# A change to a kernel

A Trainium2 kernel in raw Bass. Each change is traced through the code before it is run; then its result is given, and at the end why.

## The inputs

From the reference program:

~~~python
kernel_name = 'mk_seq_preln_d2_jaxref_r4_89e0f9'
~~~

The reference program's inputs, by name, type and shape:

~~~text
L0_attn_x: float32 [2, 4096, 512]
L0_attn_in_proj_w: float32 [512, 2048]
L0_attn_conv_w: float32 [1024, 1, 4]
L0_attn_conv_b: float32 [1024]
L0_attn_x_proj_w: float32 [1024, 160]
L0_attn_dt_proj_w: float32 [128, 1024]
L0_attn_dt_proj_b: float32 [1024]
L0_attn_out_proj_w: float32 [1024, 512]
L0_attn_A_log: float32 [1024, 16]
L0_attn_D_param: float32 [1024]
L0_ffn_factors: float32 [8, 512, 512]
L0_ffn_bias: float32 [512]
L1_attn_Wq: float32 [512, 512]
L1_attn_Wk: float32 [512, 512]
L1_attn_Wv: float32 [512, 512]
L1_attn_Wo: float32 [512, 512]
L1_attn_rms_w: float32 [512]
L1_ffn_ln_gamma: float32 [512]
L1_ffn_ln_beta: float32 [512]
L1_ffn_spline_bases: float32 [64, 8, 16]
L1_ffn_spline_slopes: float32 [64, 8, 16]
L1_ffn_output_scale: float32 [64]
~~~

## The kernel

This version passes the check below. Parts that the changes do not touch are left out, as marked.

~~~python
import numpy as np
import concourse.bass as bass
from concourse import mybir
from contextlib import ExitStack
F32 = mybir.dt.float32
F32R = mybir.dt.float32r
BF16 = mybir.dt.bfloat16
I32 = mybir.dt.int32
ALU = mybir.AluOpType
ACT = mybir.ActivationFunctionType
AX = mybir.AxisListType
P = 128
T = 512
# ... lines 14 to 17 left out
def wait(eng, sem, value):
    if not isinstance(value, int) or value > 0:
        eng.wait_ge(sem, value)
class Ring:
    def __init__(self, order, full, taken):
        self.order, self.full, self.taken = order, full, taken
        self.at = {use: q for q, (use, _) in enumerate(order)}
        self.per = {e: sum(1 for _, x in order if x == e) for e in taken}
    def bank(self, use):
        return self.at[use] % 2
    def filled(self, use, period):
# ... lines 29 to 37 left out
        sem, value = self.emptied(self.order[q + len(self.order)][0], period)
        return sem, value - self.per[self.order[q + len(self.order)][1]]
def mamba_block(nc, x, in_w, chan, xproj_w, dt_w, out_w, eye, tokmask, x1):
    BATCH, SEQ, HID = x.shape
    INTER = in_w.shape[1] // 2
    NSTATE = (xproj_w.shape[1] - dt_w.shape[0]) // 2
    RANK = dt_w.shape[0]
    KB = HID // P
    G = INTER // P
# ... lines 47 to 49 left out
    UP = 2 * NQ
    SP_ = RANK + 2 * NSTATE
# ... lines 52 to 54 left out
    TB = 4
# ... lines 56 to 59 left out
    with ctx:
        def sb(name, shape, dt=F32):
            return ctx.enter_context(nc.sbuf_tensor(name, shape, dt))
        def ps(name, shape):
            return ctx.enter_context(nc.psum_tensor(name, shape, F32))
        def sem(name):
            return ctx.enter_context(nc.semaphore(name))
        w_in = sb("w_in", [P, KB, 2 * INTER])
        w_xp = sb("w_xp", [P, G, SP_])
        w_dt = sb("w_dt", [P, INTER])
        w_out = sb("w_out", [P, G, HID])
        ch = sb("ch", [P, G, 7 + NSTATE])
        ident = sb("ident", [P, P])
        skip_w = sb("skip_w", [P, G, 64])
# ... lines 74 to 76 left out
        dts = sb("dts", [P, 2, T])
        xnT = sb("xnT", [P, KB, T])
        hid = [sb(f"hid{i}", [P, T + 3]) for i in range(2)]
        hist = sb("hist", [P, BATCH, G, 3])
        u = [sb(f"u{i}", [P, G, T]) for i in range(2)]
        gate = sb("gate", [P, G, T])
# ... lines 83 to 103 left out
        Y = [ps(f"Y{r}", [P, T]) for r in range(2)]
        PJ = [ps(f"PJ{i}", [P, T]) for i in range(2)]
# ... lines 106 to 110 left out
        conv_done, u_ready, gate_ready = sem("conv_done"), sem("u_ready"), sem("gate_ready")
# ... lines 112 to 114 left out
        bc_stored, sp_steps, pe_steps = sem("bc_stored"), sem("sp_steps"), sem("pe_steps")
# ... lines 116 to 119 left out
        z_ready, sum_done, y_ready = sem("z_ready"), sem("sum_done"), sem("y_ready")
        res_loaded = [sem(f"res_loaded{i}") for i in range(2)]
        x1_ready = sem("x1_ready")
        x1_stored = [sem(f"x1_stored{i}") for i in range(2)]
# ... lines 124 to 126 left out
        def uses(name, *which):
            return [((name, j), "dve" if name == "out" else "act") for j in which]
        two = (0, 1)
# ... lines 130 to 158 stand in the diff
        def periods(eng, body):
            for b in range(BATCH):
                body(0, b, b, b == 0, False)
# ... lines 162 to 167 left out
        def _(sp):
            def held(sem_, value):
                wait(sp, sem_, value)
                sp.sem_inc(sp_steps, 1)
            for cols, loaded in ((slice(0, INTER), w_hid_loaded), (slice(INTER, 2 * INTER), w_loaded)):
                for m in range(KB):
                    sp.dma_start(w_in[:, m, cols], in_w[m * P:(m + 1) * P, cols]).then_inc(loaded, 16)
            sp.dma_start(w_xp[:], xproj_w.rearrange("(g p) n -> p g n", p=P)).then_inc(w_loaded, 16)
# ... lines 176 to 196 left out
            def body(i, b, c, first, last):
                i_prev, b_prev, c_prev = (i, 0, c - 1) if b else (i - 1, 1, c - 1)
                i_next, b_next = (i + 1, 0) if b else (i, 1)
                for k in range(U):
# ... lines 201 to 218 left out
                    if not first:
# ... lines 220 to 227 left out
                        if k == 11:
                            store_x1(i_prev, b_prev, c_prev, 2)
                        if k == 12:
# ... lines 231 to 237 stand in the diff
            for j in range(NT):
                load_res(NI - 1, 1, NCH - 1, j)
                store_x1(NI - 1, 1, NCH - 1, j)
            for j in range(2):
                sp.wait_ge(x1_stored[j], 16 * 2 * NCH)
        @block.gpsimd
        def _(pool):
# ... lines 245 to 248 left out
            def ln_power(c_next, half):
                wait(pool, stats_ready, 2 * c_next + half + 1)
                nc.gpsimd.tensor_tensor(rstd[:], ve[:], minus_half[:, 0:2], ALU.pow).then_inc(rstd_ready, 1)
            def ssm_power(c_next):
                wait(pool, ssq_ready, c_next + 1)
                nc.gpsimd.tensor_tensor(rssm.rearrange("p j n -> p (j n)"), ssq.rearrange("p j n -> p (j n)"),
                                        minus_half[:], ALU.pow).then_inc(rssm_ready, 1)
            def spread_b(c_next, nq):
                pool.wait_ge(ssm_ready, c_next + 1)
# ... lines 258 to 292 left out
        def _(act):
            act.dma_start(xt[:], x_v[0, 0, :, 0:2, :]).then_inc(x_loaded, 16)
            act.dma_start(ch[:], chan).then_inc(small_loaded, 16)
            act.dma_start(ident[:], eye).then_inc(small_loaded, 16)
# ... lines 297 to 302 left out
            for r in range(2):
                rows = slice(64 * r, 64 * r + 64)
# ... lines 305 to 307 left out
            def take(ring_, use, period, out, part=P):
                act.wait_ge(ring_.full, ring_.filled(use, period))
                nc.scalar.copy(out, PJ[ring_.bank(use)][0:part, :]).then_inc(ring_.taken["act"], 1)
            def take_x(ring_, j, period):
                act.wait_ge(ring_.full, ring_.filled(("xT", j), period))
                nc.scalar.copy(xnT[:, :, j * P:(j + 1) * P],
                               PJ[ring_.bank(("xT", j))][:].rearrange("p (k t) -> p k t", k=KB)
                               ).then_inc(ring_.taken["act"], 1)
            def take_hid(ring_, m, period, c_next, slot):
# ... lines 317 to 323 stand in the diff
            def silu_u(c_next, slot, h):
                act.wait_ge(conv_done, c_next * G + (h + 1) * G // 2)
                part = u[slot][:, h * G // 2:(h + 1) * G // 2, :]
                nc.scalar.activation(part, part, ACT.Silu).then_inc(u_ready, 1)
            def square(ring_, n, period):
                act.wait_ge(ring_.full, ring_.filled(("xp", n), period))
                bank = PJ[ring_.bank(("xp", n))][:, 0:2 * SP_].rearrange("p (j n) -> p j n", j=2)
                nc.scalar.activation(ssm_sq[:, 2 * n:2 * n + 2, :], bank, ACT.Square).then_inc(sq_ready, 1)
                nc.scalar.copy(ssm[:, 2 * n:2 * n + 2, :], bank).then_inc(ring_.taken["act"], 1)
            def turned(ring_, period):
                act.wait_ge(ring_.full, ring_.filled(("turn", 0), period))
                nc.scalar.copy(by_block(dtnT[:]), PJ[ring_.bank(("turn", 0))][:].rearrange(
                    "p (b q) -> p b q", b=TB)).then_inc(ring_.taken["act"], 1)
                act.wait_ge(ring_.full, ring_.filled(("turn", 1), period))
                nc.scalar.copy(by_block(cT), PJ[ring_.bank(("turn", 1))][0:NSTATE, :].rearrange(
                    "p (b q) -> p b q", b=TB)).then_inc(ring_.taken["act"], 1)
            def dt_bias(ring_, p, period):
                for gi in range(2):
                    use = (f"dt{p}", gi)
                    act.wait_ge(ring_.full, ring_.filled(use, period))
                    nc.scalar.activation(dt[p % 2][:, gi, :], PJ[ring_.bank(use)][:], ACT.Identity,
                                         bias=ch[:, 2 * p + gi, 6:7]).then_inc(ring_.taken["act"], 1)
# ... lines 346 to 370 left out
            def body(i, b, c, first, last):
                nc.scalar.preload_act_table_set(EXP_LN_SET)
                def late(k):
                    if k in GATE_AT:
                        m = GATE_AT[k]
                        if m >= 6:
                            wait(act, y_ready, c * G)
                            take_gate(steady, m, c)
                        elif not last:
                            wait(act, y_ready, c * G + 2 * (m // 2) + 2)
                            take_gate(steady, m, c)
                        else:
                            act.drain().then_inc(steady.taken["act"], 1)
                    if k in HID_AT:
                        if last:
# ... lines 386 to 406 stand in the diff
                    if k == K_TURN and not last:
                        turned(steady, c)
                def long_piece(k):
                    if k in (5, 8):
                        half = slice(0, G // 2) if k == 5 else slice(G // 2, G)
                        nc.scalar.activation(gate[:, half, :], gate[:, half, :], ACT.Silu).then_inc(gate_ready, 1)
# ... lines 413 to 419 left out
                for k in range(U):
                    p, nq, gi = k // UP, k % UP // 2, k % 2
                    for n in range(4):
                        if k % UP == 0 and n == 0:
                            wait(act, dt_ready, PAIRS * c + p + 1)
                        wait(act, scan_done, 4 * (c * U + k) + n - 1)
                        nc.scalar.activation(DA[n % 2][:], dt[p % 2][:, gi, :], ACT.Exp,
                                             scale=ch[:, 2 * p + gi, 7 + 4 * nq + n:8 + 4 * nq + n]).then_inc(da_ready, 1)
                        if n == 1:
                            late(k - 1)
                        if n == 2:
                            early(k)
                    long_piece(k - 1)
            periods(act, body)
        @block.vector
        def _(dve):
            def ln_stats(c_next, half):
                wait(dve, x_loaded, 16 * (2 * c_next + half + 1))
# ... lines 438 to 443 left out
                nc.vector.tensor_scalar(ve[:], mv[:, :, 1], 1.0, LN_EPS, ALU.mult, ALU.add).then_inc(stats_ready, 1)
            def ln_apply(c_next, half):
                wait(dve, rstd_ready, 2 * c_next + half + 1)
                for j in range(2):
                    last_ = nc.vector.tensor_scalar(xt[:, j, :], xt[:, j, :], mv[:, j, 0:1], rstd[:, j:j + 1],
# ... lines 449 to 455 stand in the diff
                dve.drain()
                dve.wait_ge(s_, v)
                nc.vector.tensor_copy(hist[:, b_next, m, :], h_[:, T:T + 3])
# ... lines 459 to 466 stand in the diff
                nc.vector.tensor_reduce(ssq[:, :, 0], ssm_sq[:, :, 0:RANK], AX.X, ALU.add)
                nc.vector.tensor_reduce(ssq[:, :, 1:3], ssm_sq[:, :, RANK:].rearrange("p j (q n) -> p j q n", q=2),
                                        AX.X, ALU.add)
                dve.drain()
                nc.vector.tensor_scalar(ssq[:, :, 0], ssq[:, :, 0], 1.0 / RANK, SSM_EPS, ALU.mult, ALU.add)
                nc.vector.tensor_scalar(ssq[:, :, 1:3], ssq[:, :, 1:3], 1.0 / NSTATE, SSM_EPS, ALU.mult, ALU.add)
                dve.drain().then_inc(ssq_ready, 1)
            def ssm_norm(ring_, period, c_next):
                wait(dve, rssm_ready, c_next + 1)
# ... lines 476 to 484 left out
            def dt_floor(ring_, p, period):
                s_, v = ring_.emptied((f"dt{p}", 1), period)
                dve.wait_ge(s_, v)
                nc.vector.tensor_scalar_min(dts[:], dt[p % 2][:], 30.0).then_inc(dt_min, 1)
            def dt_max(p, n):
                dve.wait_ge(dt_log, n + 1)
                nc.vector.tensor_tensor(dt[p % 2][:], dt[p % 2][:], dts[:], ALU.max).then_inc(dt_ready, 1)
# ... lines 492 to 498 stand in the diff
                wait(dve, res_loaded[j % 2], 16 * (c_prev * 2 + j // 2 + 1))
                nc.vector.tensor_tensor(res[:, j % 2, :], PJ[ring_.bank(("out", j))][:], res[:, j % 2, :], ALU.add
                                        ).then_inc(x1_ready, 1)
                dve.wait_ge(x1_ready, c_prev * NT + j + 1)
                dve.sem_inc(ring_.taken["dve"], 1)
            def y_out(p, c, slot):
                wait(dve, gate_ready, 2 * c + p // 2 + 1)
                dve.wait_ge(sum_done, c * U + UP * (p + 1))
                for r in range(2):
                    nc.vector.tensor_tensor(u[slot][:, 2 * p + r, :], Y[r][:], gate[:, 2 * p + r, :], ALU.mult
                                            ).then_inc(y_ready, 1)
# ... lines 510 to 567 left out
        def _(pe):
            def bank_of(ring_, use, period):
                sem_, value = ring_.before(use, period)
                wait(pe, sem_, value)
                return PJ[ring_.bank(use)]
            def turn_x(ring_, j, period, c_next):
                if j % 2 == 0:
                    wait(pe, xn_ready, 2 * c_next + j // 2 + 1)
                bank = bank_of(ring_, ("xT", j), period)
                for kb in range(KB):
                    last_ = nc.tensor.transpose(bank[:, kb * P:(kb + 1) * P], xt[:, j % 2, kb * P:(kb + 1) * P], ident[:])
                last_.then_inc(ring_.full, 1)
            def project(ring_, use, period, lo):
                bank = bank_of(ring_, use, period)
                for kb in range(KB):
# ... lines 583 to 596 stand in the diff
                for j in range(NT):
                    last_ = nc.tensor.transpose(bank[:, j * P:(j + 1) * P], ssm[:, j, 0:RANK], ident[:])
                last_.then_inc(ring_.full, 1)
                bank = bank_of(ring_, ("turn", 1), period)
                for j in range(NT):
                    last_ = nc.tensor.transpose(bank[0:NSTATE, j * P:(j + 1) * P], ssm[:, j, RANK + NSTATE:], ident[:])
                last_.then_inc(ring_.full, 1)
            def dt_proj(ring_, p, period):
                if p == 0:
                    pe.wait_ge(*ring_.emptied(("turn", 0), period))
                for gi in range(2):
                    bank = bank_of(ring_, (f"dt{p}", gi), period)
                    lo = (2 * p + gi) * P
                    nc.tensor.matmul(bank[:], w_dt[:, lo:lo + P], dtnT[:], start=True, stop=True).then_inc(ring_.full, 1)
            def turn_dtu(ring_, p, n, period):
                wait(pe, dtu_ready, n + 1)
# ... lines 613 to 619 stand in the diff
                    last_ = nc.tensor.matmul(bank[:], u[slot][:, g, j * P:(j + 1) * P], w_out[:, g, :],
                                             start=(g == 0), stop=(g == G - 1))
                return last_
            def b_product(k):
                nq, gi = k % UP // 2, k % 2
                for tb in range(TB):
                    for i in range(4):
                        rows = slice(32 * i, 32 * i + 32)
                        last_ = nc.tensor.matmul(BU[:, i * T:(i + 1) * T].rearrange("p (t b n) -> p b t n", b=TB, n=4)[:, tb], dtuT[rows, gi, tb, :],
                                                 spread[rows, nq, tb].rearrange("p t n -> p (t n)"),
                                                 start=True, stop=True, tile_position=(32 * i, 0))
                last_.then_inc(dbu_ready, 1)
            def skip_product(p, slot):
# ... lines 633 to 639 stand in the diff
                    for r in range(2):
                        rows = slice(64 * r, 64 * r + 64)
                        for gi in range(2):
                            last_ = nc.tensor.matmul(
                                Y[r][y_rows(r, gi), :], ident[rows, rows], s[(k_even + gi) % SLOTS][rows, n, :],
                                start=False, stop=(n == 3 and k_even % UP == UP - 2),
                                tile_position=(64 * r, y_rows(r, gi).start))
                last_.then_inc(sum_done, 1)
            pe.wait_ge(small_loaded, 48)
            for j in range(NT):
                turn_x(ahead, j, 0, 0)
            pe.wait_ge(ahead.taken["act"], NT)
            pe.wait_ge(w_hid_loaded, 16 * KB)
# ... lines 653 to 660 stand in the diff
                project(ahead, ("gate", m), 0, INTER + m * P)
            turn_dtu(ahead, 0, 0, 0)
            for m in (4, 5):
                project(ahead, ("gate", m), 0, INTER + m * P)
            pe.wait_ge(ahead.taken["act"], ahead.per["act"])
            pe.wait_ge(consts_ready, 2)
            def body(i, b, c, first, last):
                def sums(k):
# ... lines 669 to 672 left out
                    if k_even % UP == 0 and part == 0:
                        wait(pe, y_ready, c * G + 2 * (k_even // UP))
                        pe.sem_inc(pe_steps, 1)
                        skip_product(k_even // UP, b)
                    pe.wait_ge(z_ready, c * 2 * U + 2 * k - 1 if part == 0 else c * 2 * U + 2 * (k - 1))
                    pe.sem_inc(pe_steps, 1)
                    y_sum(k_even, part)
                def passed():
                    pe.drain().then_inc(steady.full, 1)
                def before(k):
# ... lines 683 to 692 stand in the diff
                def main(k):
                    if k in GATE_AT:
                        m = GATE_AT[k]
                        if m >= 6 or not last:
# ... lines 697 to 699 left out
                    if k in OUT_AT:
# ... lines 701 to 704 left out
                        else:
                            pe.wait_ge(y_ready, (c - 1) * G + G // 2 * (part + 1))
                            bank = PJ[steady.bank(("out", j))]
                            if part == 0:
                                bank_of(steady, ("out", j), c)
# ... lines 710 to 717 stand in the diff
                        else:
                            if k == 13:
# ... lines 720 to 726 stand in the diff
                        if p:
                            pe.wait_ge(*steady.emptied((f"tr{p}", 1), c))
                        elif not first:
                            pe.wait_ge(*steady.emptied(("tr0", 1), c - 1))
                    if k < UP and k % 2 == 0:
# ... lines 732 to 745 stand in the diff
                pe.wait_ge(z_ready, NCH * 2 * U - 1 + part)
                y_sum(U - 2, part)
            pe.wait_ge(y_ready, G * NCH)
            for j in range(NT):
                if j >= 2:
                    pe.wait_ge(after.taken["dve"], j - 1)
                for part in range(2):
                    last_ = out_proj(PJ[after.bank(("out", j))], j, part, 1)
                last_.then_inc(after.full, 1)
def blocks_after(nc, x1, w, out):
    BATCH, SEQ, HID = x1.shape
    KB = HID // P
    RANKS = w["factors"].shape[0]
    TILES = BATCH * SEQ // P
    HEADS, HD = 16, 32
    HG = HEADS * HD // P
# ... lines 762 to 765 left out
    RMS_EPS = 1e-5
# ... lines 767 to 770 left out
    with ctx:
        def sb(name, shape, dt=F32):
            return ctx.enter_context(nc.sbuf_tensor(name, shape, dt))
        def sem(name):
            return ctx.enter_context(nc.semaphore(name))
# ... lines 776 to 778 left out
        ident = sb("ident2", [P, P])
        ones = sb("ones", [P, P])
# ... lines 781 to 807 left out
        vv = [sb(f"vv{i}", [P, HID]) for i in range(2)]
        kd = [sb(f"kd{i}", [P, HID]) for i in range(2)]
        qTs = sb("qTs", [P, HG, P])
        qdT = sb("qdT", [P, HG, P])
        kTs = sb("kTs", [P, HG, P])
        scm = sb("scm", [P, 4, HG, P])
        w_part = [x2_all[:], scm[:].rearrange("p r g n -> p r (g n)")]
        w_sum = qk_all[:]
# ... lines 816 to 822 stand in the diff
        rrms = [sb(f"rrms{i}", [P, 1]) for i in range(2)]
        aTs = [sb(f"aTs{i}", [P, KB, P], F32R) for i in range(2)]
        x3 = [sb(f"x3_{i}", [P, HID]) for i in range(2)]
        x3n = [sb(f"x3n{i}", [P, HID]) for i in range(2)]
# ... lines 827 to 839 left out
        ohx = [sb(f"ohx{i}", [P, NTILE + DS]) for i in range(2)]
        ln = {n: (sb(f"st_{n}", [P, 6]), sb(f"mv_{n}", [P, 2]), sb(f"sd_{n}", [P, 1]), sb(f"rd_{n}", [P, 1]))
# ... lines 842 to 848 stand in the diff
        taken = {n: sem(f"taken_{n}") for n, _ in USES}
        def bank(name):
            return banks[AT[name] % 8]
        def num(t):
            return t[1] if t[0] is None else t[0] * 4 + t[1]
# ... lines 854 to 874 left out
        high_ready = {n: sem(f"high_ready_{n}") for n in ("xT", "x2T", "aT")}
        names = ("w_loaded2", "part_loaded0", "part_loaded1", "part_used", "setup_dve", "setup_act", "setup_pool", "setup_pe",
                 "xa_ready", "x1b_ready", "x2_ready", "xb_ready", "rot_parts", "qk_ready", "kd_ready", "qd_ready",
# ... lines 878 to 884 stand in the diff
        ohx_stored = [sem(f"ohx_stored{i}") for i in range(2)]
        var_ready = {n: sem(f"var_ready_{n}") for n in ln}
# ... lines 887 to 898 left out
        def _(sp):
            def held(sem_, value):
                wait(sp, sem_, value)
                sp.sem_inc(sp_steps, 1)
# ... lines 903 to 982 left out
        def _(act):
# ... lines 984 to 994 left out
            nc.scalar.copy(sign_b[:], banks[0][:]).then_inc(S["setup_act"], 1)
            def take(name, a, dst, view=lambda p: p[:]):
                act.wait_ge(filled[name], num(a) + 1)
                nc.scalar.copy(dst, view(bank(name))).then_inc(taken[name], 1)
            def take_high(name, a, parts):
                act.wait_ge(filled[name], num(a) + 1)
                nc.scalar.copy(parts[0][:].rearrange("p k n -> p (k n)"), bank(name)[:]).then_inc(high_ready[name], 1)
            def root(n, a, lag):
                wait(act, var_ready[n], num(a) + 1)
                nc.scalar.activation(ln[n][2][:], ln[n][1][:, 1:2], ACT.Sqrt, bias=LN_EPS).then_inc(sd_ready[n], 1)
            flat = "p (k n) -> p k n"
            def body(t):
                if valid(back(t, 1)):
                    a = back(t, 1)
                    wait(act, filled["ffn"], num(a))
                    take_high("xT", a, xaT)
                if valid(back(t, 2)):
                    a = back(t, 2)
                    wait(act, filled["v"], num(a))
                    take_high("x2T", a, xbT)
                if valid(back(t, 5)):
# ... lines 1016 to 1023 stand in the diff
                    act.wait_ge(filled["qT"], num(a) + 1)
                    nc.scalar.copy(qTs[:].rearrange("p k n -> p (k n)"), bank("qT")[:]).then_inc(qt_copied, 1)
                    take("kT", a, kTs[:].rearrange("p k n -> p (k n)"))
# ... lines 1027 to 1030 left out
                if valid(back(t, 2)):
                    a = back(t, 2)
                    s_ = a[1] % 2
                    wait(act, filled["kT"], num(a) - 1)
# ... lines 1035 to 1037 left out
                    wait(act, filled["at"], num(a) - 1)
# ... lines 1039 to 1041 left out
                if valid(back(t, 5)):
                    a = back(t, 5)
                    wait(act, S["xf_ready"], num(a) + 1)
                    wait(act, S["scored"], num(a) - 1)
# ... lines 1046 to 1060 stand in the diff
            dve.wait_ge(S["w_loaded2"], 16 * 16)
            dve.wait_ge(S["setup_pool"], 1)
            nc.vector.tensor_reduce(smean[:], tab[:, 1, :].rearrange("a (j g) -> a j g", g=GRID), AX.X, ALU.add
# ... lines 1064 to 1098 left out
            def norm(n, a, x_, dst, done):
# ... lines 1100 to 1102 left out
                nc.vector.tensor_scalar(dst, x_, ln[n][1][:, 0:1], ln[n][3][:], ALU.subtract, ALU.mult).then_inc(done, 1)
            def low(name, a, parts):
                dve.wait_ge(high_ready[name], num(a) + 1)
# ... lines 1106 to 1111 stand in the diff
                xs = ohx[s_][:, NTILE:NTILE + DS]
                dve.wait_ge(S["sg_ready"], num(a) + 1)
                nc.vector.tensor_tensor(pr[:], sg[s_][:], sign_b[:], ALU.mult)
# ... lines 1115 to 1151 left out
            def body(t):
                s5, s3, s2, s1, s4 = back(t, 5), back(t, 3), back(t, 2), back(t, 1), back(t, 4)
                if valid(s1):
                    low("xT", s1, xaT)
                if valid(s5):
                    stats("c", x3[s5[1] % 2][:])
# ... lines 1158 to 1164 stand in the diff
                    wait(dve, filled["at"], num(s3))
                    nc.vector.tensor_tensor(qdT[:].rearrange("p k n -> p (k n)"), bank("qT")[:],
                                            q_dec[:].rearrange("p k n -> p (k n)"), ALU.mult).then_inc(taken["qT"], 1)
# ... lines 1168 to 1178 left out
                if valid(t):
                    wait(dve, filled["xT"], num(t) - 1)
# ... lines 1181 to 1186 left out
                    nc.vector.scalar_tensor_tensor(x2[s1[1] % 4][:], bank("ffn")[:], float(RANKS) ** -0.5,
                                                   x1t[s1[1] % 2][:], ALU.mult, ALU.add)
# ... lines 1189 to 1223 left out
                    nc.vector.scalar_tensor_tensor(x3[s_][:], bank("wo")[:], rrms[s_][:], x2[s4[1] % 4][:],
                                                   ALU.mult, ALU.add).then_inc(taken["wo"], 1)
# ... lines 1226 to 1236 left out
        def _(pe):
# ... lines 1238 to 1242 left out
            def free(name, t):
                before = user_before(name, t)
                if before is not None:
                    pe.wait_ge(taken[before[0]], num(before[1]) + 1)
                return bank(name)
            def turn(name, t, src):
                b_ = free(name, t)
                for k in range(KB):
                    last_ = nc.tensor.transpose(b_[:, k * P:(k + 1) * P], src[:, k * P:(k + 1) * P], ident[:])
                last_.then_inc(filled[name], 1)
            def product(name, t, src, n):
                b_ = free(name, t)
# ... lines 1255 to 1259 left out
                last_.then_inc(filled[name], 1)
            def body(t):
                s1, s2, s3, s4 = back(t, 1), back(t, 2), back(t, 3), back(t, 4)
                if valid(s1):
                    pe.wait_ge(S["xa_ready"], num(s1) + 1)
                    turn("xT", t, xa[s1[1] % 2])
                if valid(s2):
# ... lines 1267 to 1274 stand in the diff
                    turn("kT", t, qk[s3[1] % 2][:, 1, :])
                if valid(s1):
                    pe.wait_ge(taken["xT"], num(s1) + 1)
                    product("ffn", t, xaT, "f")
                if valid(s2):
                    pe.wait_ge(taken["x2T"], num(s2) + 1)
                    for name in ("q", "k", "v"):
                        product(name, t, xbT, name)
                if valid(s3):
                    pe.wait_ge(qt_copied, num(s3) + 1)
                    pe.wait_ge(taken["kT"], num(s3) + 1)
                    for r in range(4):
                        free(f"sc{r}", t)
                    for g in range(HG):
                        for r in range(4):
                            rows = slice(HD * r, HD * r + HD)
                            last_ = nc.tensor.matmul(bank(f"sc{r}")[:, g * P:(g + 1) * P], kTs[rows, g, :],
                                                     qTs[rows, g, :], start=True, stop=True,
                                                     tile_position=(HD * r, 0))
# ... lines 1294 to 1300 stand in the diff
                    pe.wait_ge(S["kd_ready"], num(s3) + 1)
                    pe.wait_ge(taken["v"], num(s3) + 1)
                    b_ = free("kvu", t)
                    for g in range(HG):
                        cols = slice(g * P, (g + 1) * P)
                        last_ = nc.tensor.matmul(b_[:, cols], kd[s_][:, cols], vv[s_][:, cols],
                                                 start=(g == 0), stop=(g == HG - 1), skip_group_check=True)
                    last_.then_inc(filled["kvu"], 1)
                    pe.wait_ge(taken["qT"], num(s3) + 1)
                    if s3[0] is not None or s3[1] >= 2:
                        pe.wait_ge(S["kv_ready"], num(s3) - 1)
# ... lines 1312 to 1325 stand in the diff
        finish(nc, out_v, ohx_d, dict(
            R=w_part, od=decay[:].rearrange("p r g n -> p r (g n)"),
            eq=x1t[0][:].rearrange("p (t g) -> p t g", g=GRID), prod=qk_all, banks=banks,
            ident=ident, ones=ones, tab=tab, grid16=grid16, acc=acc,
# ... lines 1330 to 1334 left out
def finish(nc, out_v, ohx_d, buf, NTILE, DS, GRID, TILES):
    N = 4
    R, od, eq, prod, banks = buf["R"], buf["od"], buf["eq"], buf["prod"], buf["banks"]
    oq, ident, ones, tab, grid16 = buf["oq"], buf["ident"], buf["ones"], buf["tab"], buf["grid16"]
    acc, ext_T, ext_diag, ext = buf["acc"], buf["ext_T"], buf["ext_diag"], buf["ext"]
    ohTs, e, rdn, v16, gi, gf, gt, bsel, ssel = (buf[n] for n in (
# ... lines 1341 to 1343 left out
        def sem(name):
            return ctx.enter_context(nc.semaphore(name))
# ... lines 1346 to 1485 left out
def constants():
# ... lines 1487 to 1493 left out
    full = np.where(diff[None] >= 0, r[:, None, None] ** np.maximum(diff, 0)[None], 0.0)
# ... lines 1495 to 1513 left out
def kernel(**inputs):
# ... lines 1515 to 1544 left out
    x1 = nc.dram_tensor("x1", shape, F32, kind="Internal").ap()
# ... lines 1546 to 1551 left out
~~~

## The check

Each version is built for the chip and then run in the instruction-level simulator with its race detector on. The run must end, and the outputs must be finite and agree with the reference within bounds. A version can fail by a data race, a semaphore race, a deadlock, NaN or inf, wrong values, a read of memory that it has not written, or a refusal by the build. The simulator fills memory that was never written with NaN and refuses most reads of bytes that still belong to an earlier tile.

## Change 1, to the kernel above

~~~diff
--- before.py
+++ after.py
@@ -130,29 +130,31 @@
         ahead = ring(uses("xT", 0, 1, 2, 3) + uses("hid", *range(G)) + uses("xp", *two) + uses("turn", *two)
                      + uses("dt0", *two) + uses("gate", 0, 1, 2, 3) + uses("tr0", *two) + uses("gate", 4, 5), "ahead")
         steady = ring(uses("dt1", *two) + uses("out", 0) + uses("gate", 6, 7) + uses("out", 1) + uses("tr1", *two)
-                      + uses("xT", 0, 1) + uses("out", 2, 3) + uses("xT", 2, 3) + uses("dt2", *two)
-                      + uses("hid", 0, 1) + uses("tr2", *two) + uses("hid", 2) + uses("dt3", *two)
-                      + uses("hid", 3, 4, 5, 6, 7) + uses("gate", 0, 1) + uses("tr3", *two) + uses("xp", *two)
-                      + uses("gate", 2, 3) + uses("turn", *two) + uses("dt0", *two) + uses("gate", 4, 5)
-                      + uses("tr0", *two), "steady")
+                      + uses("xT", 0, 1) + uses("out", 2, 3) + uses("dt2", *two) + uses("xT", 2, 3)
+                      + uses("hid", 0, 1) + uses("tr2", *two) + uses("hid", 2, 3, 4, 5) + uses("dt3", *two)
+                      + uses("hid", 6, 7) + uses("gate", 0, 1) + uses("tr3", *two) + uses("xp", *two)
+                      + uses("gate", 2, 3) + uses("turn", *two) + uses("dt0", *two) + uses("gate", 4)
+                      + uses("tr0", *two) + uses("gate", 5), "steady")
         after = ring(uses("out", *range(NT)), "after")
-        GATE_AT = {3: 6, 4: 7, 21: 0, 22: 1, 25: 2, 26: 3, 29: 4, 30: 5}
+        GATE_AT = {3: 6, 4: 7, 21: 0, 22: 1, 26: 2, 27: 3, 30: 4, 31: 5}
         OUT_AT = {1: (0, 0), 2: (0, 1), 5: (1, 0), 6: (1, 1), 8: (2, 0), 9: (2, 1), 10: (3, 0), 11: (3, 1)}
         RES_AT = {3: 0, 6: 1, 10: 2, 11: 3}
         HID_AT = {13 + m: m for m in range(G)}
-        XT_AT = {8: (0, 1), 12: (2, 3)}
-        DT_AT = {0: 1, 12: 2, 16: 3, 28: 0}
-        MIN_AT = {0: 1, 13: 2, 16: 3, 28: 0}
-        LOG_AT = {1: 1, 13: 2, 18: 3, 28: 0}
-        MAX_AT = {3: 1, 14: 2, 22: 3, 30: 0}
-        DTU_AT = {4: 1, 14: 2, 22: 3, 30: 0}
+        XT_AT = {7: (0, 1), 12: (2, 3)}
+        DT_AT = {0: 1, 12: 2, 19: 3, 29: 0}
+        MIN_AT = {0: 1, 12: 2, 19: 3, 29: 0}
+        LOG_AT = {1: 1, 12: 2, 20: 3, 29: 0}
+        MAX_AT = {3: 1, 13: 2, 22: 3, 30: 0}
+        DTU_AT = {4: 1, 13: 2, 22: 3, 30: 0}
         TR_AT = {7: 1, 15: 2, 23: 3, 31: 0}
         Y_AT = {9: 0, 17: 1, 25: 2}
-        XP_AT = {23: 0, 24: 1}
-        K_TURN, K_SUMS, K_NORM = 27, 25, 26
+        XP_AT = {23: (0,), 24: (1, 2), 25: (3,)}
+        K_TURN, K_SUMS, K_NORM = 28, 26, 27
         def y_rows(r, gi):
             at = 64 * (gi if r == 0 else 1 - gi)
             return slice(at, at + 64)
+        def in_time(ap):
+            return ap.rearrange("p (b q) -> p q b", b=TB)
         def by_block(ap):
             return ap.rearrange("p (q b) -> p b q", b=TB)
         block = ctx.enter_context(nc.Block())
@@ -231,7 +233,7 @@
                             store_x1(i_prev, b_prev, c_prev, 3)
                     if k == 9 and not last:
                         load_x(steady, ("xT", 1), c, b_next, i_next, 1)
-                    if k == 28 and not last:
+                    if k == 29 and not last:
                         store_bc(steady, c, 1 - b)
             periods(sp, body)
             sp.wait_ge(bc_stored, 16 * NCH)
@@ -317,7 +319,8 @@
                 wait(act, conv_done, c_next * G + m - 1)
                 act.wait_ge(ring_.full, ring_.filled(("hid", m), period))
                 bank = PJ[ring_.bank(("hid", m))]
-                nc.scalar.activation(u[slot][:, m, :], bank[:], ACT.Identity, bias=ch[:, m, 4:5], scale=ch[:, m, 3:4])
+                nc.scalar.activation(in_time(u[slot][:, m, :]), bank[:].rearrange("p (q b) -> p q b", b=TB), ACT.Identity,
+                                     bias=ch[:, m, 4:5], scale=ch[:, m, 3:4])
                 nc.scalar.copy(hid[m % 2][:, 3:T + 3], bank[:]).then_inc(ring_.taken["act"], 1)
             def take_gate(ring_, m, period):
                 take(ring_, ("gate", m), period, gate[:, m, :])
@@ -386,21 +389,19 @@
                             act.drain().then_inc(steady.taken["act"], 1)
                         else:
                             take_hid(steady, HID_AT[k], c, c + 1, 1 - b)
-                    if k == 12:
-                        dt_bias(steady, 2, c)
-                    if k in XP_AT and not last:
-                        if k == 23:
-                            for q in range(2):
-                                wait(act, x1_stored[q], 32 * c)
-                        square(steady, XP_AT[k], c)
-                def early(k):
                     if k in XT_AT:
                         for j in XT_AT[k]:
                             if last:
                                 act.drain().then_inc(steady.taken["act"], 1)
                             else:
                                 take_x(steady, j, c)
-                    if k in (0, 16) or (k == 28 and not last):
+                    if k in (24, 25) and not last:
+                        if k == 24:
+                            for q in range(2):
+                                wait(act, x1_stored[q], 32 * c)
+                        square(steady, k - 24, c)
+                def early(k):
+                    if k in DT_AT and not (last and DT_AT[k] == 0):
                         dt_bias(steady, DT_AT[k], c)
                     if k in TR_AT and not (last and k == 31):
                         take_dtu(steady, TR_AT[k], c)
@@ -449,7 +450,7 @@
                                                     ALU.subtract, ALU.mult)
                 last_.then_inc(xn_ready, 1)
             def conv(ring_, m, period, b_next, slot):
-                out = u[slot][:, m, :]
+                out = in_time(u[slot][:, m, :])
                 h_ = hid[m % 2]
                 nc.vector.tensor_copy(h_[:, 0:3], hist[:, b_next, m, :])
                 s_, v = ring_.emptied(("hid", m), period)
@@ -459,8 +460,8 @@
                 for tap in range(3):
                     if tap > 0:
                         dve.drain()
-                    last_ = nc.vector.scalar_tensor_tensor(out, h_[:, tap:tap + T], ch[:, m, tap:tap + 1], out,
-                                                           ALU.mult, ALU.add)
+                    last_ = nc.vector.scalar_tensor_tensor(out, h_[:, tap:tap + T].rearrange("p (q b) -> p q b", b=TB),
+                                                           ch[:, m, tap:tap + 1], out, ALU.mult, ALU.add)
                 last_.then_inc(conv_done, 1)
             def ssm_sums(c_next):
                 wait(dve, sq_ready, 2 * (c_next + 1))
@@ -492,7 +493,9 @@
             def dt_times_u(p, n, c_of, slot):
                 dve.wait_ge(u_ready, 2 * (c_of + 1))
                 dve.wait_ge(dt_ready, n + 1)
-                nc.vector.tensor_tensor(dts[:], dt[p % 2][:], u[slot][:, 2 * p:2 * p + 2, :], ALU.mult
+                nc.vector.tensor_tensor(dts[:].rearrange("p g (b q) -> p g b q", b=TB),
+                                        dt[p % 2][:].rearrange("p g (q b) -> p g b q", b=TB),
+                                        u[slot][:, 2 * p:2 * p + 2, :].rearrange("p g (b q) -> p g b q", b=TB), ALU.mult
                                         ).then_inc(dtu_ready, 1)
             def add_res(ring_, j, period, c_prev):
                 dve.wait_ge(ring_.full, ring_.filled(("out", j), period))
@@ -583,14 +586,17 @@
                     last_ = nc.tensor.matmul(bank[:], w_in[:, kb, lo:lo + P], xnT[:, kb, :],
                                              start=(kb == 0), stop=(kb == KB - 1))
                 last_.then_inc(ring_.full, 1)
-            def x_proj(ring_, n, period, c_next, slot):
-                wait(pe, u_ready, 2 * (c_next + 1))
-                bank = bank_of(ring_, ("xp", n), period)
-                for j in range(2):
-                    for g in range(G):
-                        last_ = nc.tensor.matmul(bank[:, j * SP_:(j + 1) * SP_], by_block(u[slot][:, g, :])[:, 2 * n + j],
-                                                 w_xp[:, g, :], start=(g == 0), stop=(g == G - 1))
-                last_.then_inc(ring_.full, 1)
+            def x_proj(ring_, tb, period, c_next, slot):
+                use = ("xp", tb // 2)
+                if tb % 2 == 0:
+                    wait(pe, u_ready, 2 * (c_next + 1))
+                    bank_of(ring_, use, period)
+                bank = PJ[ring_.bank(use)]
+                for g in range(G):
+                    last_ = nc.tensor.matmul(bank[:, tb % 2 * SP_:(tb % 2 + 1) * SP_], u[slot][:, g, tb * P:(tb + 1) * P],
+                                             w_xp[:, g, :], start=(g == 0), stop=(g == G - 1))
+                if tb % 2 == 1:
+                    last_.then_inc(ring_.full, 1)
             def turn_ssm(ring_, period, c_next):
                 wait(pe, ssm_ready, c_next + 1)
                 bank = bank_of(ring_, ("turn", 0), period)
@@ -613,7 +619,7 @@
                 for gi in range(2):
                     bank = bank_of(ring_, (f"tr{p}", gi), period)
                     for tb in range(TB):
-                        last_ = nc.tensor.transpose(bank[:, tb * P:(tb + 1) * P], by_block(dts[:, gi, :])[:, tb], ident[:])
+                        last_ = nc.tensor.transpose(bank[:, tb * P:(tb + 1) * P], dts[:, gi, tb * P:(tb + 1) * P], ident[:])
                     last_.then_inc(ring_.full, 1)
             def out_proj(bank, j, part, slot):
                 for g in range(G // 2 * part, G // 2 * part + G // 2):
@@ -633,7 +639,8 @@
                 for r in range(2):
                     rows = slice(64 * r, 64 * r + 64)
                     for gi in range(2):
-                        nc.tensor.matmul(Y[r][y_rows(r, gi), :], skip_w[rows, 2 * p + gi, :], u[slot][rows, 2 * p + gi, :],
+                        nc.tensor.matmul(by_block(Y[r][y_rows(r, gi), :]), skip_w[rows, 2 * p + gi, :],
+                                         u[slot][rows, 2 * p + gi, :].rearrange("p (b q) -> p b q", b=TB),
                                          start=True, stop=False, tile_position=(64 * r, y_rows(r, gi).start))
             def y_sum(k_even, part):
                 for n in range(2 * part, 2 * part + 2):
@@ -653,8 +660,8 @@
             for m in range(G):
                 project(ahead, ("hid", m), 0, m * P)
             pe.wait_ge(w_loaded, 16 * (KB + 3))
-            for n in range(2):
-                x_proj(ahead, n, 0, 0, 0)
+            for tb in range(TB):
+                x_proj(ahead, tb, 0, 0, 0)
             turn_ssm(ahead, 0, 0)
             dt_proj(ahead, 0, 0)
             for m in range(4):
@@ -683,10 +690,7 @@
                     if k in TR_AT and not (last and k == 31):
                         p = TR_AT[k]
                         turn_dtu(steady, p, PAIRS * c + (p if p else PAIRS), c)
-                    if k in XT_AT:
-                        for j in XT_AT[k]:
-                            passed() if last else turn_x(steady, j, c, c + 1)
-                    if k in (0, 16) or (k == 28 and not last):
+                    if k in DT_AT and not (last and DT_AT[k] == 0):
                         dt_proj(steady, DT_AT[k], c)
                     if k == K_TURN and not last:
                         turn_ssm(steady, c, c + 1)
@@ -710,8 +714,12 @@
                             last_ = out_proj(bank, j, part, 1 - b)
                             if part == 1:
                                 last_.then_inc(steady.full, 1)
-                    if k == 12:
-                        dt_proj(steady, 2, c)
+                    if k in XT_AT:
+                        for j in XT_AT[k]:
+                            if last:
+                                passed()
+                            else:
+                                turn_x(steady, j, c, c + 1)
                     if k in HID_AT:
                         if last:
                             passed()
@@ -720,7 +728,8 @@
                                 pe.wait_ge(*steady.emptied(("xT", 3), c))
                             project(steady, ("hid", HID_AT[k]), c, HID_AT[k] * P)
                     if k in XP_AT and not last:
-                        x_proj(steady, XP_AT[k], c, c + 1, 1 - b)
+                        for tb in XP_AT[k]:
+                            x_proj(steady, tb, c, c + 1, 1 - b)
                 for k in range(U):
                     if k % UP == 0:
                         p = k // UP
@@ -732,14 +741,14 @@
                         wait(pe, spread_ready, NQ * c + k // 2 + 1)
                     wait(pe, scan_done, 4 * (c * U + k))
                     b_product(k)
-                    sums_first = k == 12 or (k % 2 == 1 and k != 11)
-                    if k % 2 == 1 and sums_first:
+                    sums_first = k % 2 == 1 and k != 11
+                    if sums_first:
                         sums(k)
                     before(k)
-                    if k % 2 == 0 and sums_first:
+                    if k == 12:
                         sums(k)
                     main(k)
-                    if not sums_first:
+                    if not sums_first and k != 12:
                         sums(k)
             periods(pe, body)
             for part in range(2):
@@ -816,7 +825,6 @@
         kv = [sb(f"kv{i}", [P, HG, P]) for i in range(BATCH)]
         kvd = sb("kvd", [P, HG, P])
         kvu = sb("kvu", [P, HG, P])
-        at_s = [sb(f"at_s{i}", [P, HID]) for i in range(2)]
         junk = sb("junk", [P, HID])
         sdiag = junk[0:NTILE, :].rearrange("a (i j) -> a i j", j=DS)
         rsum = [sb(f"rsum{i}", [P, 1]) for i in range(2)]
@@ -842,7 +850,7 @@
               for n in ("a", "b", "c", "d")}
         banks = [ctx.enter_context(nc.psum_tensor(f"bank{i}", [P, HID], F32)) for i in range(8)]
         ohx_d = nc.dram_tensor("ohx_d", (TILES, P, NTILE + DS), F32, kind="Internal").ap()
-        USES = [("xT", 1), ("x2T", 2), ("aT", 4), ("qT", 3), ("kT", 3), ("ffn", 1), ("q", 2), ("k", 2), ("v", 2),
+        USES = [("xT", 1), ("x2T", 2), ("ss", 4), ("qT", 3), ("kT", 3), ("ffn", 1), ("q", 2), ("k", 2), ("v", 2),
                 ("sc0", 3), ("sc1", 3), ("sc2", 3), ("sc3", 3), ("wo", 4), ("kvu", 3), ("at", 3)]
         AT = {n: p for p, (n, _) in enumerate(USES)}
         filled = {n: sem(f"filled_{n}") for n, _ in USES}
@@ -878,7 +886,7 @@
                  "kvd_ready", "kvu_ready", "kv_ready", "rms_ready", "x3_ready", "x3n_ready", "r_ready",
                  "xf_normed", "xf_scaled", "xf_ready", "sg_ready", "ohx_ready", "scored")
         S = {n: sem(n) for n in names}
-        sp_steps, qt_copied = sem("sp_steps2"), sem("qt_copied")
+        sp_steps, qt_copied, pe_steps = sem("sp_steps2"), sem("qt_copied"), sem("pe_steps2")
         x1_loaded = [sem(f"x1_loaded{i}") for i in range(2)]
         rot_loaded = [sem(f"rot_loaded{i}") for i in range(2)]
         r_stored = [sem(f"r_stored{i}") for i in range(2)]
@@ -1016,8 +1024,12 @@
                     root("c", back(t, 5), 5)
                 if valid(back(t, 4)):
                     a = back(t, 4)
-                    wait(act, filled["wo"], num(a))
-                    take_high("aT", a, aTs)
+                    s_ = a[1] % 2
+                    act.wait_ge(filled["ss"], num(a) + 1)
+                    wait(act, S["x3_ready"], num(a) - 1)
+                    nc.scalar.activation(rsum[s_][:], bank("ss")[:, 0:1], ACT.Sqrt, bias=RMS_EPS, scale=1.0 / HID
+                                         ).then_inc(S["rms_ready"], 1)
+                    act.drain().then_inc(taken["ss"], 1)
                 if valid(back(t, 3)):
                     a = back(t, 3)
                     wait(act, filled["sc3"], num(a))
@@ -1046,15 +1058,12 @@
                     nc.scalar.activation(sg[a[1] % 2][:], xf[a[1] % 2][:], ACT.Sign).then_inc(S["sg_ready"], 1)
                 if valid(back(t, 3)):
                     a = back(t, 3)
-                    s_ = a[1] % 2
-                    act.drain()
+                    wait(act, filled["ss"], num(a))
                     act.wait_ge(filled["at"], num(a) + 1)
-                    wait(act, S["x3_ready"], num(a) - 1)
-                    nc.scalar.activation(junk[:], bank("at")[:], ACT.Square, accum_out=rsum[s_][:])
-                    nc.scalar.copy(at_s[s_][:], bank("at")[:])
-                    act.drain().then_inc(taken["at"], 1)
-                    nc.scalar.activation(rsum[s_][:], rsum[s_][:], ACT.Sqrt, bias=RMS_EPS, scale=1.0 / HID
-                                         ).then_inc(S["rms_ready"], 1)
+                    nc.scalar.activation(junk[:], bank("at")[:], ACT.Square)
+                    wait(act, filled["wo"], num(a))
+                    nc.scalar.copy(aTs[0][:].rearrange("p k n -> p (k n)"), bank("at")[:])
+                    act.drain().then_inc(high_ready["aT"], 1)
             steps(act, body)
         @block.vector
         def _(dve):
@@ -1106,6 +1115,11 @@
                 nc.vector.tensor_tensor(parts[1][:].rearrange("p k n -> p (k n)"), bank(name)[:],
                                         parts[0][:].rearrange("p k n -> p (k n)"), ALU.subtract
                                         ).then_inc(taken[name], 1)
+            def low_at(a):
+                dve.wait_ge(high_ready["aT"], num(a) + 1)
+                nc.vector.tensor_tensor(aTs[1][:].rearrange("p k n -> p (k n)"), bank("at")[:],
+                                        aTs[0][:].rearrange("p k n -> p (k n)"), ALU.subtract
+                                        ).then_inc(taken["at"], 1)
             def score(a):
                 s_ = a[1] % 2
                 oh = ohx[s_][:, 0:NTILE]
@@ -1158,7 +1172,7 @@
                 if valid(s2):
                     low("x2T", s2, xbT)
                 if valid(s4):
-                    low("aT", s4, aTs)
+                    low_at(s4)
                 if valid(s3):
                     dve.wait_ge(filled["qT"], num(s3) + 1)
                     dve.wait_ge(qt_copied, num(s3) + 1)
@@ -1267,8 +1281,12 @@
                     pe.wait_ge(S["xb_ready"], num(s2) + 1)
                     turn("x2T", t, xb[s2[1] % 2])
                 if valid(s4):
-                    pe.wait_ge(taken["at"], num(s4) + 1)
-                    turn("aT", t, at_s[s4[1] % 2])
+                    pe.wait_ge(high_ready["aT"], num(s4) + 1)
+                    b_ = free("ss", t)
+                    for k in range(KB):
+                        last_ = nc.tensor.matmul(b_[:, 0:1], junk[:, k * P:(k + 1) * P], ones[:, 0:1],
+                                                 start=(k == 0), stop=(k == KB - 1))
+                    last_.then_inc(filled["ss"], 1)
                 if valid(s3):
                     pe.wait_ge(S["qk_ready"], num(s3) + 1)
                     turn("qT", t, qk[s3[1] % 2][:, 0, :])
@@ -1294,7 +1312,7 @@
                             if g == HG - 1:
                                 last_.then_inc(filled[f"sc{r}"], 1)
                 if valid(s4):
-                    pe.wait_ge(taken["aT"], num(s4) + 1)
+                    pe.wait_ge(taken["at"], num(s4) + 1)
                     product("wo", t, aTs, "o")
                 if valid(s3):
                     s_ = s3[1] % 2
@@ -1312,14 +1330,17 @@
                     b_ = free("at", t)
                     for g in range(HG):
                         cols = slice(g * P, (g + 1) * P)
-                        nc.tensor.matmul(b_[:, cols], qdT[:, g, :], kv[s_][:, g, :], start=(g == 0), stop=False,
+                        nc.tensor.matmul(b_[:, cols], kv[s_][:, g, :], qdT[:, g, :], start=(g == 0), stop=False,
                                          skip_group_check=True)
                     for r in range(4):
                         pe.wait_ge(taken[f"sc{r}"], num(s3) + 1)
-                        for g in range(HG):
-                            cols = slice((4 * g + r) * HD, (4 * g + r + 1) * HD)
-                            last_ = nc.tensor.matmul(b_[:, cols], scm[:, r, g, :], vv[s_][:, cols], start=False,
-                                                     stop=(r == 3 and g == HG - 1), skip_group_check=True)
+                    pe.sem_inc(pe_steps, 1)
+                    for g in range(HG):
+                        for r in range(4):
+                            head = slice((4 * g + r) * HD, (4 * g + r + 1) * HD)
+                            last_ = nc.tensor.matmul(b_[HD * r:HD * (r + 1), g * P:(g + 1) * P], vv[s_][:, head],
+                                                     scm[:, r, g, :], start=False, stop=(r == 3 and g == HG - 1),
+                                                     tile_position=(0, HD * r), skip_group_check=True)
                     last_.then_inc(filled["at"], 1)
             steps(pe, body)
         region.close()
~~~

### Trace

1. Diff, hunk by hunk.
   - `steady` is reordered (dt2 before xT 2,3; dt3 after hid 5; gate 4, tr0, gate 5), and the `*_AT` tables are retimed, with `31: 5` new in `GATE_AT`. `in_time` is new.
   - `store_bc` moves to k 29.
   - `take_hid` and `conv` write `u` in block order.
   - ACT's `late`/`early` are regrouped.
   - `dt_times_u`, `x_proj`, `turn_dtu` and `skip_product` follow the new layout of `u` and `dts`.
   - PE's `before`/`main` and the sums order are regrouped.
   - Second kernel: `at_s` goes, use "aT" becomes "ss" (bank 2), and attention is produced transposed. Square goes to `junk`, the row sums come by matmul with `ones`, `low_at` is new, and so is semaphore `pe_steps`.

2. Layout of `u`. `by_block` gives time = 4q + b, and `in_time` of a row stored as (b q) walks q then b, which is time order. `take_hid` reads the bank as (q b), so element (q, b) lands at b*128 + q. `conv` views `h_[:, tap:tap + T]` the same way and keeps its drains. `x_proj` reads `tb*P:(tb+1)*P`, which is block tb. `dt_times_u` pairs `dt` in (q b) with `u` in (b q) and leaves `dts` in blocks, which `turn_dtu` reads contiguously. `skip_product` writes `by_block(Y…)`, so Y stays in time order; `y_out` then overwrites `u` in time order, as `out_proj` wants. The layouts agree.

3. Split of `x_proj`. At k 23 tb 0 takes the bank of xp 0; at 24 tb 1 raises `full` and tb 2 takes xp 1; at 25 tb 3 raises `full`. That is two raises for two uses. The start of tb 1 clears written-bits over the bank but not the finished data of tb 0 (the Trainium skill's PSUM page), and nothing accumulates there later. It closes.

4. PE's order against `steady`. k 0 dt1; 1-2 out0; 3 gate6; 4 gate7; 5-6 out1; 7 tr1 then xT 0,1; 8-9 out2; 10-11 out3; 12 dt2 then xT 2,3; 13 hid0; 14 hid1; 15 tr2, hid2; 16-18 hid3-5; 19 dt3, hid6; 20 hid7; 21-22 gate0,1; 23 tr3, xp; 26-27 gate2,3; 28 turn; 29 dt0; 30 gate4; 31 tr0, gate5. This equals the ring, of 44 uses: 40 for ACT and 4 for DVE. The PE side is consistent.

5. ACT's order. The loop runs `late(k - 1)` at n == 1 and `early(k)` at n == 2. early(0) dt1; late(3), late(4) gate6,7; early(7) tr1; late(7), in trip 8, xT 0,1; early(12) dt2; late(12) xT 2,3; late(13), late(14) hid0,1; early(15) tr2; late(15) to late(18) hid2-5; early(19) dt3; late(19), late(20) hid6,7; late(21), late(22) gate0,1; early(23) tr3; late(24), late(25) xp; late(26), late(27) gate2,3; early(28) turn; early(29) dt0; late(30), in trip 31, gate4; early(31) tr0. Every use so far is in ring order.

6. Who takes gate 5? It needs `late(31)`, since `take_gate` stands under `if k in GATE_AT` inside `late`. U is 32: NSTATE spans 4 values n for each of NQ groups, `Y_AT` and `k_even % UP` fit UP = 8, PAIRS is 4, and `TR_AT` has key 31. `for k in range(U)` calls `late(-1)` through `late(30)`. `late(-1)` at the start of the next period finds no key. The loop is printed whole: after it stands `periods(act, body)`, and the diff does not touch it. The old table ended at 30, so the loop was long enough then. Lines 413 to 419 are left out, inside or after `long_piece`; the printed calls give no take of gate 5 there.

7. Consequence by count. With `steady` period 0 finished, `taken["act"]` has risen by 39 where the ring counts 40. PE in period 1, trip 0: dt1 use 0 looks back to the second tr0, which is satisfied. dt1 use 1 looks back to gate 5, value 40; ACT's `dt_bias` takes dt1 use 0 and supplies the fortieth rise, so PE goes on. ACT then takes dt1 use 1, giving 41.

8. DVE in period 1, trip 0: `MIN_AT` 0 calls `dt_floor`, which does `dve.wait_ge` on `ring_.emptied(("dt1", 1), period)`, nominally 40 + 2 = 42. The semaphore is at 41. Which rise would come next? ACT's next act use is gate 6, through `late(3)` in trip 4. Before it ACT must pass `wait(act, scan_done, 4 * (c * U + k) + n - 1)` for trips 1 to 3, and those scans are DVE's, standing behind the blocked wait. DVE's call site is left out, but the name and table put it early in the period, and `dt_max` for the same pair at 3 follows it. ACT waits for DVE and DVE for ACT: a stall on every schedule. Were it somehow passed, the deficit would grow by one per period until PE waited on a use that it has not yet issued.

9. Second kernel, attention. `kv` as stationary and `qdT` moving give [feature, token]; each head writes partitions 32r at columns g*P, feature (4g+r)*32, with `tile_position=(0, HD * r)` fitting a 32-column tile. The first start clears the whole bank in all quadrants, and the later matmuls overwrite or add as needed. The operands are legal.

10. Handshakes there. Square's write to `junk` waits for `filled["ss"]` at num(a), the previous tile's sum. The write to `aTs[0]` waits for `filled["wo"]` at num(a). The drain raises `high_ready["aT"]` after both. `low_at` reads bank 7 and raises `taken["at"]`, which gates wo and, through `free`, the next use "k". "ss" frees bank 2 through a drain after its Sqrt. `at` for s3 follows wo of s4 on PE, so no cycle shows. The filling of `ones` is in lines left out.

11. Weighing. The layout, ring order and attention rewrite trace clean. The fault is gate 5 at key 31, which ACT's lagged `late(k - 1)` never reaches; its missing increment stalls DVE and ACT early in the second period, before any output is complete. The forecast is a deadlock. The remaining doubt is the lines left out around `long_piece`.

Verdict before the run: it deadlocks (chance of passing: 14 in 100).

### Result

The version deadlocked.

~~~text
DeadlockException: Deadlock detected!
simulate(): machine quiescent with 51 timeline(s) still parked — deadlock:
  core 0 I-10645: parked on SemWait { wait: SyncWait { sync_type: semaphore, id: 127, ant_name: Some("scan_done"), wait_mode: sem_ge_imm, wait_value: Some(136), wait_reg: None }, receive_overhead_ns: 29 }
  core 0 I-132: parked on SemWait { wait: SyncWait { sync_type: semaphore, id: 124, ant_name: Some("spread_ready"), wait_mode: sem_ge_imm, wait_value: Some(8), wait_reg: None }, receive_overhead_ns: 0 }
  core 0 I-2298: parked on SemWait { wait: SyncWait { sync_type: semaphore, id: 127, ant_name: Some("scan_done"), wait_mode: sem_ge_imm, wait_value: Some(133), wait_reg: None }, receive_overhead_ns: 8 }
[cut]
~~~

## Trying a fix

Steps 6 to 8 found it. ACT's scan_done 133 fits trip k 1, n 2, and PE's 136 fits k 2, both with c 1; spread_ready 8 likely waits downstream. The message is cut. ACT must run late(U - 1) after its loop, keeping gate 5 behind tr0.

~~~diff
--- before.py
+++ after.py
@@ -432,4 +432,5 @@
                             early(k)
                     long_piece(k - 1)
+                late(U - 1)
             periods(act, body)
         @block.vector
~~~

After the loop, late(31) matches only GATE_AT, so it supplies the fortieth rise per period and keeps ACT's order tr0, gate 5, dt1. Its y_ready threshold, c * G + 6, is met by Y_AT 25, and PE fills gate 5 after ACT has taken tr0, so no cycle appears. In the last period the drain supplies the count. The untested second kernel and the later periods are the remaining risk. Chance of passing: 77 in 100.

The patched version passed the check.

The run confirms that `late(U - 1)` cures the stall and that the whole change passes in the simulator; it was not run on a chip. It tests no hunk alone, and nothing shows what waited for `spread_ready` 8, a guess at left-out lines. By the ring of two banks, "PE fills gate 5 after ACT has taken tr0" holds for the first tr0 use only. The next period's first Exp now queues behind the take of gate 5.

## Why change 1 failed

A consumer that lags by one trip runs keys only up to `U - 2` unless its loop has a tail or it takes the last key in the next period. ACT reads `GATE_AT` through `late(k - 1)`, while PE reads it in `main(k)`. The old table ended at `30: 5`, which `late(30)` still reached. A chip would hang too, by the code's own counts (not run); the Trainium skill's page on debugging hangs lists unsatisfiable semaphore waits as a cause.

The trace in hindsight. The forecast of a deadlock was right, and steps 6 to 8 decided it; the steps that decide it hold. The closing aside of step 8 is off: the deficit need not grow, since with one take missing PE would already stop at gate 6 in trip 3 of period 1, where its bank (last used by the second dt1) nominally waits for 42 and only the take of gate 6 itself could follow 41. Step 6 inferred U as 32, and the message bears it out. Step 8 rested on the left-out call site of `dt_floor` and on the scans being DVE's; the stop before the first scan of trip 1 agrees, but the part of the message that is shown does not name that wait. The doubt about lines around `long_piece` is settled, since the patched version passes with one take added. The trace named no second fault, and the run showed none.

To carry over. When a table key moves to the last loop index, check every consumer that reads the table one trip late: here the producer reached key 31 and the taker did not. Then count one ring period's takes against the uses owed.
